# A change to a kernel

A Trainium2 kernel in raw Bass. Each change is traced through the code before it is run; then its result is given, and at the end why.

## The inputs

The reference program's inputs, by name, type and shape:

~~~text
L0_attn_a_x: float32 [8, 1024, 128]
L0_attn_a_Wqkv: float32 [384, 128]
L0_attn_a_bqkv: float32 [384]
L0_attn_a_gq: float32 [128]
L0_attn_a_gk: float32 [128]
L0_attn_a_Wout: float32 [128, 128]
L0_attn_a_bout: float32 [128]
L0_attn_a_gout: float32 [128]
L0_attn_b_time_decay: float32 [128]
L0_attn_b_time_first: float32 [128]
L0_attn_b_time_mix_k: float32 [1, 1, 128]
L0_attn_b_time_mix_v: float32 [1, 1, 128]
L0_attn_b_time_mix_r: float32 [1, 1, 128]
L0_attn_b_Wk: float32 [128, 128]
L0_attn_b_Wv: float32 [128, 128]
L0_attn_b_Wr: float32 [128, 128]
L0_attn_b_Wo: float32 [128, 128]
L0_ffn_Wr: float32 [8, 128]
L0_ffn_br: float32 [8]
L0_ffn_Wl1: float32 [8, 128, 512]
L0_ffn_bl1: float32 [8, 512]
L0_ffn_Wl2: float32 [8, 256, 128]
L0_ffn_bl2: float32 [8, 128]
L0_ffn_biases_N: float32 [8]
~~~

## The kernel

This version passes the check below. Parts that the changes do not touch are left out, as marked.

~~~python
from contextlib import ExitStack
import concourse.bass as bass
from concourse import mybir
F32 = mybir.dt.float32
BF16 = mybir.dt.bfloat16
I32 = mybir.dt.int32
U32 = mybir.dt.uint32
ALU = mybir.AluOpType
ACT = mybir.ActivationFunctionType
AX = mybir.AxisListType
P = 128
BATCH, SEQ, D = 8, 1024, 128
TOKENS = BATCH * SEQ
TPC = 4
CHUNK = TPC * P
HALVES = SEQ // CHUNK
CHUNKS = TOKENS // CHUNK
TILES = TOKENS // P
HEADS, DH = 16, 8
NE, TOPK, HID = 8, 2, 256
HCH = HID // P
REGION = TOKENS + P
STEP = 4
XTILES = -(-(TOKENS * TOPK // P + NE - 1) // STEP) * STEP
LOADED = XTILES + 4
RES_W = D + HEADS
RES_PITCH = 256
LN_EPS, RMS_EPS, LIN_EPS = 1e-5, 1.1920929e-07, 1e-6
NO_PAST = -1e38
B_QKV, B_OUT = 0, 3 * D
B_UP, B_DOWN = B_OUT + D, B_OUT + D + NE * 2 * HID
B_ALL = B_DOWN + NE * D
K_ID, K_TRI, K_BLOCK = 0, P, 2 * P
K_HEAD = 3 * P
K_IOTA = K_HEAD + HEADS
K_REGION = K_IOTA + NE
K_PART = K_REGION + NE
K_TILE = K_PART + 1
K_ALL = K_TILE + LOADED
V_DECAY, V_FIRST, V_MIXK, V_MIXV, V_MIXR = range(5)
def program(nc, x, cosine, sine, consts, w_qkv, w_out, g_qk, g_qk_swapped, g_out, bias_cols, w_router,
            router_rows, w_up, w_down, channel, w_k, w_v, w_r, w_o, out):
    with ExitStack() as ctx:
        def sb(name, shape, dt=F32):
            return ctx.enter_context(nc.sbuf_tensor(name, shape, dt))
        def sem(name):
            return ctx.enter_context(nc.semaphore(name))
        def sem2(name):
            return [sem(f"{name}{c}") for c in range(HALVES)]
        def dram(name, shape, dt=F32):
            return nc.dram_tensor(name, shape, dt).ap()
        x1_dram = dram("x1_dram", [TOKENS, D])
        x3_dram = dram("x3_dram", [TOKENS, D])
        queue_dram = dram("queue_dram", [NE * REGION, D])
        result_dram = dram("result_dram", [XTILES * P, D])
        split_dram = dram("split_dram", [3, B_ALL], BF16)
        k_sb = sb("k_sb", [P, K_ALL])
        wqkv_sb = sb("wqkv_sb", [P, 3 * D])
# ... lines 59 to 66 left out
        expo = sb("expo", [P, 4, CHUNK])
        cos_sb, sin_sb = (expo[:, 2 * i:2 * i + 2, :].rearrange("p a (t d) -> p (a t) d", d=D) for i in range(2))
        ex = sb("ex", [P, 4, CHUNK])
        past, past_j = (ex[0:1, 2 * i:2 * i + 2, :].rearrange("p a n -> p (a n)")[:, 0:(NE - 1) * LOADED].rearrange(
            "p (e t) -> p e t", e=NE - 1) for i in range(2))
        rope_c = sb("rope_c", [P, SEQ // P, 2 * D])
        rope_s = sb("rope_s", [P, SEQ // P, 2 * D])
# ... lines 74 to 87 left out
        wnow_sb = sb("wnow_sb", [P, 3, D])
        wpast_sb = sb("wpast_sb", [P, 3, D])
        wo_sb = sb("wo_sb", [P, D])
        zeros = sb("zeros", [P, D])
        ident = k_sb[:, K_ID:K_ID + P]
        xin = [sb(f"xin{c}", [P, TPC, D]) for c in range(HALVES)]
        xmid = [sb(f"xmid{c}", [P, TPC, D]) for c in range(HALVES)]
        xres = [sb(f"xres{c}", [P, TPC, D]) for c in range(HALVES)]
        hmix = sb("hmix", [P, TPC, D])
        hffn = [sb(f"hffn{c}", [P, TPC, D]) for c in range(HALVES)]
        stats = sb("stats", [P, TPC, 6])
        meanvar = sb("meanvar", [P, TPC, 2])
        deviation = sb("deviation", [P, TPC])
        rstd = sb("rstd", [P, TPC])
# ... lines 102 to 127 left out
        top_f = sb("top_f", [P, TPC, TOPK])
# ... lines 129 to 134 left out
        place_f = sb("place_f", [P, TPC, TOPK])
        place_i = [sb(f"place_i{c}", [P, TPC * TOPK], I32) for c in range(HALVES)]
        score_all = sb("score_all", [P, TILES, NE])
        onehot_all = sb("onehot_all", [P, TILES, TOPK, NE])
        place_all = sb("place_all", [P, TILES, TOPK])
        big = sb("big", [P, TILES, TOPK, NE])
        small_a = sb("small_a", [P, TILES, NE])
        top_all = sb("top_all", [P, TILES])
        gate_w = sb("gate_w", [P, TILES, TOPK])
        gate_sum = sb("gate_sum", [P, TILES])
        gate_all = sb("gate_all", [P, TILES, TOPK])
        back_f = sb("back_f", [P, TILES, TOPK])
        back_all = sb("back_all", [P, TILES, TOPK], I32)
        count = sb("count", [P, NE])
        count_i = sb("count_i", [P, NE], I32)
        ntile_i = sb("ntile_i", [P, NE], I32)
        ntile = sb("ntile", [P, NE])
        cum = sb("cum", [P, NE])
        cum_rows = sb("cum_rows", [P, NE])
        jump = sb("jump", [P, NE])
        shift8 = sb("shift8", [P, NE])
        tail_f = sb("tail_f", [P, NE])
        tail_i = sb("tail_i", [P, NE], I32)
        last_row = sb("last_row", [P, 1])
        expert_f = sb("expert_f", [1, LOADED])
        row_f = sb("row_f", [1, LOADED])
        row_g = sb("row_g", [1, LOADED])
        tile_row = sb("tile_row", [1, LOADED], I32)
        tile_expert = sb("tile_expert", [1, LOADED], I32)
        xtile = [sb(f"xtile{i}", [P, D]) for i in range(4)]
        xtile_t = [sb(f"xtile_t{i}", [P, P]) for i in range(2)]
        silu = [sb(f"silu{i}", [P, HID]) for i in range(2)]
        gated = [sb(f"gated{i}", [P, HID]) for i in range(2)]
        gated_t = [sb(f"gated_t{i}", [P, HID]) for i in range(2)]
        ytile = [sb(f"ytile{i}", [P, D]) for i in range(4)]
        back_i = [sb(f"back_i{c}", [P, TPC * TOPK], I32) for c in range(HALVES)]
        back_x = [sb(f"back_x{c}", [P, TPC * TOPK, D]) for c in range(HALVES)]
        gate = sb("gate", [P, TPC * TOPK])
        hseq = sb("hseq", [P, 1 + SEQ])
# ... lines 174 to 182 left out
        quad = ctx.enter_context(nc.psum_tensor("quad", [P, 4, 512], F32))
        bank = [ctx.enter_context(nc.psum_tensor(f"bank{i}", [P, 512], F32)) for i in range(4, 8)]
        ps_t, ps_vk, ps_out, ps_route = bank
        ps_up = [quad[:, 0, :], quad[:, 1, :]]
        ps_gt = [quad[:, 2, :], quad[:, 3, :]]
        ps_xt = [bank[0], bank[1]]
# ... lines 189 to 194 left out
        ps_out4 = ps_out[:, :].rearrange("p (j n) -> p j n", j=TPC)
        weights_in, rope_in, bias_in, split_out, rows_in = (
            sem("weights_in"), sem("rope_in"), sem("bias_in"), sem("split_out"), sem("rows_in"))
        dve_step, act_step, pool_step = sem("dve_step"), sem("act_step"), sem("pool_step")
        setup_done, split_done, decay_ready = sem("setup_done"), sem("split_done"), sem("decay_ready")
        x_loaded, combined = sem2("x_loaded"), sem("combined")
        x_stored = sem2("x_stored")
# ... lines 202 to 213 left out
        queued = sem2("queued")
        seen_ready, count_ready, tail_ready, tails_queued = (
            sem("seen_ready"), sem("count_ready"), sem("tail_ready"), sem("tails_queued"))
        table_ready, gate_in, gate_exp, back_ready = (
            sem("table_ready"), sem("gate_in"), sem("gate_exp"), sem("back_ready"))
        xtile_in = [sem(f"xtile_in{i}") for i in range(4)]
        xtile_turned, xtilet_ready, up_ready, silu_ready, gated_ready = (
            sem("xtile_turned"), sem("xtilet_ready"), sem("up_ready"), sem("silu_ready"), sem("gated_ready"))
        gated_turned, gatedt_ready, y_ready, ytile_ready = (
            sem("gated_turned"), sem("gatedt_ready"), sem("y_ready"), sem("ytile_ready"))
        y_stored = [sem(f"y_stored{i}") for i in range(4)]
        fetched, place_taken = sem2("fetched"), sem("place_taken")
        kvr_ready, expo_ready, ex_ready, er_ready = sem("kvr_ready"), sem("expo_ready"), sem("ex_ready"), sem("er_ready")
        rwkv_ready, mixed_ready = sem("rwkv_ready"), sem("mixed_ready")
        h3_ready, h3_turned, hseq_ready = sem("h3_ready"), sem("h3_turned"), sem("hseq_ready")
# ... lines 229 to 231 left out
        def rows(dram_ap, chunk):
            return dram_ap[bass.ds(chunk * CHUNK, CHUNK), :].rearrange("(j p) d -> p j d", p=P)
        FIRST, SECOND = 0, 1
        N_TURN, N_UP, N_GATE, N_BACK = XTILES + 3, XTILES + 2, XTILES + 1, XTILES
        SCATTERS = 16 * TPC * TOPK
        WEIGHTS = [(k_sb[:], consts), (wqkv_sb[:], w_qkv), (wout_sb[:], w_out), (wrouter_sb[:], w_router),
# ... lines 238 to 240 left out
        ROPE = [(cos_sb, cosine), (sin_sb, sine), (gqk_sb[:], g_qk), (gqks_sb[:], g_qk_swapped)]
        @block.sync
        def _(sp):
# ... lines 244 to 253 left out
            sp.wait_ge(split_out, 3 * 16)
            sp.wait_ge(setup_done, 1)
            sp.dma_start(bias_rows[0:3, :], split_dram).then_inc(rows_in, 16)
            def residual(b, src, dst, used, done, last):
                for c in range(HALVES):
                    if not last:
                        sp.wait_ge(used, b * HALVES + (done + c + 1))
                        sp.dma_start(xin[c][:], rows(src, b * HALVES + (HALVES + c))).then_inc(x_loaded[c], 16)
                    sp.wait_ge(xres_ready, b * HALVES + (dst[1] + c + 1))
                    sp.dma_start(rows(dst[0], b * HALVES + c), xres[c][:]).then_inc(x_stored[c], 16)
            def experts(f):
                for c in range(HALVES):
                    sp.wait_ge(queued[c], 16 + SCATTERS * BATCH * (f + 1))
                sp.wait_ge(tails_queued, 16 * NE * (f + 1))
                sp.wait_ge(table_ready, f + 1)
                def load(t, i):
                    row = sp.value_load(tile_row[0:1, bass.ds(t, 1)], min_val=0, max_val=NE * REGION - P)
                    sp.dma_start(xtile[i][:], queue_dram[bass.ds(row, P), :]).then_inc(xtile_in[i], 16)
                for t in range(STEP):
                    load(t, t)
                with sp.Fori(0, XTILES // STEP) as n:
                    for i in range(STEP):
                        sp.wait_ge(xtile_turned, n * STEP + (i + 1 + f * N_TURN))
                        load(n * STEP + (i + STEP), i)
                        sp.wait_ge(ytile_ready, n * STEP + (i + 1 + f * N_BACK))
                        sp.dma_start(result_dram[bass.ds(n * (STEP * P) + i * P, P), :], ytile[i][:]).then_inc(y_stored[i], 16)
                sp.wait_ge(xtile_in[STEP - 1], 16 * (LOADED // STEP) * (f + 1))
            with sp.Fori(0, BATCH - 1) as b:
                residual(b, x, (x1_dram, 0), xres_ready, 0, False)
            residual(BATCH - 1, x, (x1_dram, 0), xres_ready, 0, True)
# ... lines 284 to 294 left out
            def final(b, last):
                for c in range(HALVES):
                    sp.wait_ge(combined, b * HALVES + (CHUNKS + c + 1))
                    sp.dma_start(rows(out, b * HALVES + c), xmid[c][:]).then_inc(out_stored[c], 16)
                    if not last:
                        sp.dma_start(xin[c][:], rows(x3_dram, b * HALVES + (HALVES + c))).then_inc(x_loaded[c], 16)
            with sp.Fori(0, BATCH - 1) as b:
                final(b, False)
            final(BATCH - 1, True)
            for c in range(HALVES):
                sp.wait_ge(out_stored[c], 16 * (BATCH + 1))
        @block.gpsimd
        def _(pool):
            def scatter(b, c, f):
                pool.wait_ge(place_ready, b * HALVES + (c + 1 + f * CHUNKS))
                pool.sem_inc(place_taken, 1)
                for j in range(TPC):
                    for k in range(TOPK):
                        m = j * TOPK + k
                        nc.gpsimd.indirect_dma_start(
                            queue_dram, bass.IndirectOffsetOnAxis(ap=place_i[c][:, m:m + 1], axis=0),
                            hffn[c][:, j, :], None).then_inc(queued[c], 16)
            def tails(f):
                pool.wait_ge(tail_ready, f + 1)
                for e in range(NE):
                    nc.gpsimd.indirect_dma_start(
                        queue_dram, bass.IndirectOffsetOnAxis(ap=tail_i[:, e:e + 1], axis=0),
                        zeros[:], None).then_inc(tails_queued, 16)
            def fetch(b, c, f, first=False):
                n = b * HALVES + c
                pool.sem_clear(pool_step)
                if not first:
                    pool.wait_ge(combined, b * HALVES + (c - HALVES + 1 + f * CHUNKS))
                    pool.sem_inc(place_taken, 1)
                nc.gpsimd.tensor_copy(back_i[c][:].rearrange("p (j k) -> p j k", k=TOPK),
                                      back_all[:, bass.ds(n * TPC, TPC), :]).then_inc(pool_step, 1)
                pool.wait_ge(pool_step, 1)
                for m in range(TPC * TOPK):
                    nc.gpsimd.indirect_dma_start(
                        back_x[c][:, m, :], None, result_dram,
                        bass.IndirectOffsetOnAxis(ap=back_i[c][:, m:m + 1], axis=0)).then_inc(fetched[c], 16)
            def results(f):
                pool.wait_ge(back_ready, f + 1)
                for i in range(STEP):
                    pool.wait_ge(y_stored[i], 16 * (N_BACK // STEP * (f + 1) + 1))
                for c in range(HALVES):
                    fetch(0, c, f, first=True)
            pool.wait_ge(setup_done, 1)
            for c in range(HALVES):
                pool.dma_start(queue_dram[bass.ds((c + 1) * REGION - 1, 1), :], zeros[0:1, :]).then_inc(queued[c], 16)
            with pool.Fori(0, BATCH) as b:
                for c in range(HALVES):
                    scatter(b, c, FIRST)
            tails(FIRST)
            results(FIRST)
            with pool.Fori(0, BATCH - 1) as b:
                for c in range(HALVES):
                    fetch(b + 1, c, FIRST)
                    scatter(b, c, SECOND)
            for c in range(HALVES):
                scatter(BATCH - 1, c, SECOND)
            tails(SECOND)
            results(SECOND)
            with pool.Fori(1, BATCH) as b:
                for c in range(HALVES):
                    fetch(b, c, SECOND)
        @block.scalar
        def _(act):
            step = [0]
            def begin():
                act.sem_clear(act_step)
                step[0] = 0
            def settle(ins):
                step[0] += 1
                ins.then_inc(act_step, 1)
                act.wait_ge(act_step, step[0])
# ... lines 371 to 402 left out
            def route(n1):
                deviations(var2_ready, dev2_ready, n1)
                turned(h2_turned, hffn_t[:], h2t_ready, n1)
            def plan(f):
                act.wait_ge(gate_in, f + 1)
                nc.scalar.activation(small_a[:], small_a[:], ACT.Exp).then_inc(gate_exp, 1)
            def experts(f):
                T, U, G, B = f * N_TURN, f * N_UP, f * N_GATE, f * N_BACK
                def turn_x(i, n1):
                    act.wait_ge(xtile_turned, n1)
                    nc.scalar.activation(xtile_t[i][:], ps_xt[i][:, 0:P], ACT.Copy).then_inc(xtilet_ready, 1)
# ... lines 414 to 434 left out
                nc.scalar.activation(e_r, ps_r, ACT.Exp, scale=-1.0).then_inc(er_ready, 1)
                act.wait_ge(expo_ready, n1)
                nc.scalar.activation(ex[:], expo[:], ACT.Exp).then_inc(ex_ready, 1)
            for i in range(STEP):
                act.sem_inc(y_stored[i], 16)
            with act.Fori(0, BATCH) as b:
                begin()
                for c in range(HALVES):
# ... lines 443 to 455 left out
        def _(pe):
            def turn(src):
                for j in range(TPC):
                    last = nc.tensor.transpose(ps_t[:, j * P:(j + 1) * P], src[:, j, :], ident)
                return last
            def bias(dst, column, width, stop):
                return nc.tensor.matmul(dst, ones_bf[:], bias_rows[:, bass.ds(column, width)], start=False, stop=stop)
# ... lines 463 to 515 left out
            def plan(f):
                pe.wait_ge(seen_ready, (f + 1) * CHUNKS)
                nc.tensor.matmul(ps_count, ones_bf[:], seen[:], start=True, stop=True).then_inc(count_ready, 1)
            def experts(f):
                T, G, B = f * N_TURN, f * N_GATE, f * N_BACK
                loads = f * (LOADED // STEP)
                def expert(t):
                    return pe.value_load(tile_expert[0:1, bass.ds(t, 1)], min_val=0, max_val=NE - 1)
                def turn_x(i, nload):
                    pe.wait_ge(xtile_in[i], nload)
                    nc.tensor.transpose(ps_xt[i % 2][:, 0:P], xtile[i][:], ident).then_inc(xtile_turned, 1)
                def up(i, t, n1):
                    e = expert(t)
                    pe.wait_ge(xtilet_ready, n1)
                    nc.tensor.matmul(ps_up[i], xtile_t[i][:], wup_sb[:, bass.ds(e * (2 * HID), 2 * HID)], start=True, stop=False)
                    bias(ps_up[i], e * (2 * HID) + B_UP, 2 * HID, True).then_inc(up_ready, 1)
                def turn_gated(i, n1):
                    pe.wait_ge(gated_ready, n1)
                    for h in range(HCH):
                        last = nc.tensor.transpose(ps_gt[i][:, h * P:(h + 1) * P], gated[i][:, h * P:(h + 1) * P], ident)
                    last.then_inc(gated_turned, 1)
                def down(i, t, n1):
                    e = expert(t)
                    pe.wait_ge(gatedt_ready, n1)
                    for h in range(HCH):
                        nc.tensor.matmul(ps_y[i][:, 0:D], gated_t[i][:, h * P:(h + 1) * P],
                                         wdown_sb[:, bass.ds(e * (HCH * D) + h * D, D)], start=(h == 0), stop=False)
                    bias(ps_y[i][:, 0:D], e * D + B_DOWN, D, True).then_inc(y_ready, 1)
                pe.wait_ge(table_ready, f + 1)
                for t in range(2):
                    turn_x(t, 16 * (1 + loads))
                up(0, 0, 1 + T)
                turn_x(2, 16 * (1 + loads))
                up(1, 1, 2 + T)
                turn_gated(0, 1 + G)
                with pe.Fori(0, XTILES // STEP) as n:
                    for i in range(STEP):
                        turn_x((i + 3) % STEP, (n + ((i + 3) // STEP + 1 + loads)) * 16)
                        up(i % 2, n * STEP + (i + 2), n * STEP + (i + 3 + T))
                        turn_gated((i + 1) % 2, n * STEP + (i + 2 + G))
                        down(i % 2, n * STEP + i, n * STEP + (i + 1 + B))
            def mixing(b, c):
                n1 = b * HALVES + (c + 1)
                pe.wait_ge(h3_ready, n1)
# ... lines 560 to 587 left out
        def _(dve):
            step = [0]
            def begin():
                dve.sem_clear(dve_step)
                step[0] = 0
            def settle(ins):
                step[0] += 1
                ins.then_inc(dve_step, 1)
                dve.wait_ge(dve_step, step[0])
# ... lines 597 to 604 left out
            nc.vector.memset(ones8[:], 1.0)
            nc.vector.memset(ln_eps[:], LN_EPS)
            nc.vector.memset(rms_eps[:], RMS_EPS)
            nc.vector.memset(zeros[:], 0.0)
            nc.vector.memset(hseq[:, 0:1], 0.0)
            nc.vector.memset(top[:, 0:1], NO_PAST)
            nc.vector.memset(num[:, 0:1], 0.0)
            nc.vector.memset(den[:, 0:1], 0.0)
            for c in range(HALVES):
                nc.vector.memset(vpad[c][:], 1.0)
            dve.wait_ge(weights_in, 16 * len(WEIGHTS))
            nc.vector.tensor_copy(tri_bf[:], k_sb[:, K_TRI:K_TRI + P]).then_inc(setup_done, 1)
            dve.wait_ge(rope_in, 16 * len(ROPE))
            for half in range(2):
                cols = slice(half * D, (half + 1) * D)
# ... lines 620 to 628 left out
            def layernorm(src, dst, var, dev, normed, n1):
# ... lines 630 to 635 left out
                dve.wait_ge(dev, n1)
                settle(nc.vector.reciprocal(rstd[:], deviation[:]))
                for j in range(TPC):
                    last = nc.vector.tensor_scalar(dst[:, j, :], src[:, j, :], meanvar[:, j, 0:1], rstd[:, j:j + 1],
                                                   ALU.subtract, ALU.mult)
                last.then_inc(normed, 1)
            def route(b, c, n1, chunk, f):
# ... lines 643 to 645 left out
                settle(nc.vector.tensor_tensor(score[:], ps_score, rows_sb[:, None, 0:NE].to_broadcast([P, TPC, NE]), ALU.add))
                settle(nc.vector.tensor_tensor(biased[:], score[:], rows_sb[:, None, NE:2 * NE].to_broadcast([P, TPC, NE]), ALU.add))
                nc.vector.tensor_copy(score_all[:, bass.ds(chunk * TPC, TPC), :], score[:])
                for j in range(TPC):
                    last = nc.vector.max(top8[:, j, :], biased[:, j, :])
                settle(last)
                for j in range(TPC):
                    last = nc.vector.max_index(top_at[:, j, :], top8[:, j, :], biased[:, j, :])
                settle(last)
                settle(nc.vector.tensor_copy(top_f[:], top_at[:, :, 0:TOPK]))
                settle(nc.vector.tensor_tensor(
                    onehot[:], top_f[:, :, :, None].to_broadcast([P, TPC, TOPK, NE]),
                    k_sb[:, None, None, K_IOTA:K_IOTA + NE].to_broadcast([P, TPC, TOPK, NE]), ALU.is_equal))
                nc.vector.tensor_tensor(member[:], onehot[:, :, 0, :], onehot[:, :, 1, :], ALU.add).then_inc(member_ready, 1)
# ... lines 660 to 664 left out
                settle(nc.vector.tensor_tensor(picked[:], onehot[:], place8[:, :, None, :].to_broadcast([P, TPC, TOPK, NE]), ALU.mult))
                settle(nc.vector.tensor_reduce(place_f[:], picked[:], AX.X, ALU.add))
                nc.vector.tensor_copy(place_i[c][:], place_f[:].rearrange("p j k -> p (j k)")).then_inc(place_ready, 1)
                nc.vector.tensor_copy(place_all[:, bass.ds(chunk * TPC, TPC), :], place_f[:])
            def plan(f):
                begin()
                dve.wait_ge(count_ready, f + 1)
# ... lines 672 to 679 left out
                settle(nc.vector.tensor_tensor_scan(cum[:], ones8[:], ntile[:], 0.0, ALU.mult, ALU.add))
                nc.vector.tensor_scalar(cum_rows[:], cum[:], float(P), None, ALU.mult)
                nc.vector.tensor_scalar(jump[:], ntile[:], -float(P), float(REGION), ALU.mult, ALU.add)
                nc.vector.tensor_scalar(last_row[:], count[:, NE - 1:NE], float((NE - 1) * REGION), None, ALU.add)
                settle(nc.vector.tensor_tensor(shift8[:], cum[:], ntile[:], ALU.subtract))
                settle(nc.vector.scalar_tensor_tensor(shift8[:], shift8[:], float(P), k_sb[:, K_REGION:K_REGION + NE], ALU.mult, ALU.subtract))
                tile_at = k_sb[0:1, K_TILE:K_TILE + LOADED]
                shape = [1, NE - 1, LOADED]
                settle(nc.vector.tensor_tensor(past, tile_at[:, None, :].to_broadcast(shape),
                                               cum_rows[0:1, 0:NE - 1, None].to_broadcast(shape), ALU.is_ge))
                settle(nc.vector.tensor_tensor(past_j, past, jump[0:1, 0:NE - 1, None].to_broadcast(shape), ALU.mult))
                nc.vector.tensor_reduce(expert_f[:], past.rearrange("p e t -> p t e"), AX.X, ALU.add)
                settle(nc.vector.tensor_reduce(row_f[:], past_j.rearrange("p e t -> p t e"), AX.X, ALU.add))
                nc.vector.tensor_copy(tile_expert[:], expert_f[:])
                settle(nc.vector.tensor_tensor(row_g[:], row_f[:], tile_at, ALU.add))
                nc.vector.tensor_scalar(tile_row[:], row_g[:], last_row[0:1, :], None, ALU.min).then_inc(table_ready, 1)
                settle(nc.vector.tensor_tensor(big[:], onehot_all[:], shift8[:, None, None, :].to_broadcast([P, TILES, TOPK, NE]), ALU.mult))
                settle(nc.vector.tensor_reduce(back_f[:], big[:], AX.X, ALU.add))
                nc.vector.tensor_tensor(back_all[:], back_f[:], place_all[:], ALU.add).then_inc(back_ready, 1)
                settle(nc.vector.tensor_reduce(top_all[:], score_all[:], AX.X, ALU.max))
                nc.vector.tensor_tensor(small_a[:], score_all[:], top_all[:, :, None].to_broadcast([P, TILES, NE]), ALU.subtract).then_inc(gate_in, 1)
                dve.wait_ge(gate_exp, f + 1)
# ... lines 702 to 705 left out
                settle(nc.vector.tensor_tensor(gate_all[:], gate_w[:], gate_sum[:, :, None].to_broadcast([P, TILES, TOPK]), ALU.mult))
            def experts(f):
                U, G = f * N_UP, f * N_GATE
                def gate_up(i, n1):
                    dve.wait_ge(silu_ready, n1)
                    nc.vector.tensor_tensor(gated[i][:], silu[i][:], ps_up[i][:, HID:2 * HID], ALU.mult).then_inc(gated_ready, 1)
                def turn(i, n1):
                    dve.wait_ge(gated_turned, n1)
                    nc.vector.tensor_copy(gated_t[i][:], ps_gt[i][:, 0:HID]).then_inc(gatedt_ready, 1)
                gate_up(0, 1 + U)
                with dve.Fori(0, XTILES // STEP) as n:
                    for i in range(STEP):
                        turn(i % 2, n * STEP + (i + 1 + G))
                        gate_up((i + 1) % 2, n * STEP + (i + 2 + U))
            def combine(b, c, f):
                n = b * HALVES + c
                settle(nc.vector.tensor_copy(gate[:].rearrange("p (j k) -> p j k", k=TOPK), gate_all[:, bass.ds(n * TPC, TPC), :]))
                dve.wait_ge(x_loaded[c], (b + (1 + (f + 1) * BATCH)) * 16)
                dve.wait_ge(fetched[c], (b + (1 + f * BATCH)) * SCATTERS)
                if f == SECOND:
                    dve.wait_ge(out_stored[c], (b + 1) * 16)
                for k in range(TOPK):
# ... lines 728 to 833 left out
def kernel(**inputs):
# ... lines 835 to 837 left out
    def wide(v):
        return np.ascontiguousarray(np.broadcast_to(v.reshape(1, -1), (P, v.size)))
    def dense(a):
        return np.ascontiguousarray(a)
# ... lines 842 to 847 left out
    by_feature = lambda t: dense(np.tile(np.repeat(t, 2, axis=1), (1, HEADS)).reshape(SEQ // P, P, D).transpose(1, 0, 2))
    sign = np.tile(np.array([-1.0, 1.0], np.float32), D // 2)
    cosine = by_feature(np.cos(angle).astype(np.float32))
    sine = dense(by_feature(np.sin(angle).astype(np.float32)) * sign)
    consts = np.zeros((P, K_ALL), np.float32)
    part, feature = np.arange(P), np.arange(D)
# ... lines 854 to 858 left out
    consts[:, K_REGION:K_REGION + NE] = np.arange(NE) * REGION
    consts[:, K_PART] = part
    consts[:, K_TILE:K_TILE + LOADED] = np.arange(LOADED) * P
    swap = lambda g: g.reshape(-1, 2)[:, ::-1].reshape(-1)
    biases = np.concatenate([at("bqkv"), at("bout"), ff("bl1").reshape(-1), ff("bl2").reshape(-1)])
    arrays = {
        "x": dense(at("x").reshape(TOKENS, D)),
# ... lines 866 to 878 left out
    args = {name: nc.dram_tensor(name, v.shape, mybir.dt.from_np(v.dtype), kind="ExternalInput").ap()
            for name, v in arrays.items()}
    out = nc.dram_tensor("out", (TOKENS, D), F32, kind="ExternalOutput").ap()
# ... lines 882 to 885 left out
~~~

## The check

Each version is built for the chip and then run in the instruction-level simulator with its race detector on. The run must end, and the outputs must be finite and agree with the reference within bounds. A version can fail by a data race, a semaphore race, a deadlock, NaN or inf, wrong values, a read of memory that it has not written, or a refusal by the build. The simulator fills memory that was never written with NaN and refuses most reads of bytes that still belong to an earlier tile. The race detector takes semaphore waits and drains, with what follows from them, as order. Queue order serves between TensorE's matmuls and transposes, except in the row-tile case below; on another engine it does not order a compute instruction's write after an earlier compute instruction's read, whatever the distance. It also counts as data races, when nothing orders them, two engines on one PSUM bank and 32-partition quadrant, reads included; two matmuls from different row tiles of one tiling mode into one bank and quadrant; and two Pool instructions in which different Q7 cores both read or both write the same 16 partitions, the cores being counted from each operand's start partition. A wait on an engine's compute instruction covers its earlier compute instructions. Most reads of SBUF or PSUM bytes last written under another tensor's name are refused, padding included.

## Change 1, to the kernel above

~~~diff
--- before.py
+++ after.py
@@ -19,10 +19,12 @@
 HEADS, DH = 16, 8
 NE, TOPK, HID = 8, 2, 256
 HCH = HID // P
+ROW_W = D + 2
+NO_RESULT = TOKENS * TOPK
 REGION = TOKENS + P
-STEP = 4
+STEP = 8
 XTILES = -(-(TOKENS * TOPK // P + NE - 1) // STEP) * STEP
-LOADED = XTILES + 4
+LOADED = XTILES + STEP
 RES_W = D + HEADS
 RES_PITCH = 256
 LN_EPS, RMS_EPS, LIN_EPS = 1e-5, 1.1920929e-07, 1e-6
@@ -36,7 +38,8 @@
 K_REGION = K_IOTA + NE
 K_PART = K_REGION + NE
 K_TILE = K_PART + 1
-K_ALL = K_TILE + LOADED
+K_TOKEN = K_TILE + LOADED
+K_ALL = K_TOKEN + TILES
 V_DECAY, V_FIRST, V_MIXK, V_MIXV, V_MIXR = range(5)
 def program(nc, x, cosine, sine, consts, w_qkv, w_out, g_qk, g_qk_swapped, g_out, bias_cols, w_router,
             router_rows, w_up, w_down, channel, w_k, w_v, w_r, w_o, out):
@@ -51,8 +54,8 @@
             return nc.dram_tensor(name, shape, dt).ap()
         x1_dram = dram("x1_dram", [TOKENS, D])
         x3_dram = dram("x3_dram", [TOKENS, D])
-        queue_dram = dram("queue_dram", [NE * REGION, D])
-        result_dram = dram("result_dram", [XTILES * P, D])
+        queue_dram = dram("queue_dram", [NE * REGION, ROW_W])
+        result_dram = dram("result_dram", [NO_RESULT + P + STEP, D])
         split_dram = dram("split_dram", [3, B_ALL], BF16)
         k_sb = sb("k_sb", [P, K_ALL])
         wqkv_sb = sb("wqkv_sb", [P, 3 * D])
@@ -67,7 +70,7 @@
         expo = sb("expo", [P, 4, CHUNK])
         cos_sb, sin_sb = (expo[:, 2 * i:2 * i + 2, :].rearrange("p a (t d) -> p (a t) d", d=D) for i in range(2))
         ex = sb("ex", [P, 4, CHUNK])
-        past, past_j = (ex[0:1, 2 * i:2 * i + 2, :].rearrange("p a n -> p (a n)")[:, 0:(NE - 1) * LOADED].rearrange(
+        past, past_j = (ex[:, 2 * i:2 * i + 2, :].rearrange("p a n -> p (a n)")[:, 0:(NE - 1) * LOADED].rearrange(
             "p (e t) -> p e t", e=NE - 1) for i in range(2))
         rope_c = sb("rope_c", [P, SEQ // P, 2 * D])
         rope_s = sb("rope_s", [P, SEQ // P, 2 * D])
@@ -88,13 +91,13 @@
         wnow_sb = sb("wnow_sb", [P, 3, D])
         wpast_sb = sb("wpast_sb", [P, 3, D])
         wo_sb = sb("wo_sb", [P, D])
-        zeros = sb("zeros", [P, D])
+        tail_rows = sb("tail_rows", [P, ROW_W])
         ident = k_sb[:, K_ID:K_ID + P]
         xin = [sb(f"xin{c}", [P, TPC, D]) for c in range(HALVES)]
         xmid = [sb(f"xmid{c}", [P, TPC, D]) for c in range(HALVES)]
         xres = [sb(f"xres{c}", [P, TPC, D]) for c in range(HALVES)]
         hmix = sb("hmix", [P, TPC, D])
-        hffn = [sb(f"hffn{c}", [P, TPC, D]) for c in range(HALVES)]
+        hffn = [sb(f"hffn{c}", [P, TPC, ROW_W]) for c in range(HALVES)]
         stats = sb("stats", [P, TPC, 6])
         meanvar = sb("meanvar", [P, TPC, 2])
         deviation = sb("deviation", [P, TPC])
@@ -136,15 +139,12 @@
         place_i = [sb(f"place_i{c}", [P, TPC * TOPK], I32) for c in range(HALVES)]
         score_all = sb("score_all", [P, TILES, NE])
         onehot_all = sb("onehot_all", [P, TILES, TOPK, NE])
-        place_all = sb("place_all", [P, TILES, TOPK])
         big = sb("big", [P, TILES, TOPK, NE])
         small_a = sb("small_a", [P, TILES, NE])
         top_all = sb("top_all", [P, TILES])
         gate_w = sb("gate_w", [P, TILES, TOPK])
         gate_sum = sb("gate_sum", [P, TILES])
         gate_all = sb("gate_all", [P, TILES, TOPK])
-        back_f = sb("back_f", [P, TILES, TOPK])
-        back_all = sb("back_all", [P, TILES, TOPK], I32)
         count = sb("count", [P, NE])
         count_i = sb("count_i", [P, NE], I32)
         ntile_i = sb("ntile_i", [P, NE], I32)
@@ -152,22 +152,21 @@
         cum = sb("cum", [P, NE])
         cum_rows = sb("cum_rows", [P, NE])
         jump = sb("jump", [P, NE])
-        shift8 = sb("shift8", [P, NE])
         tail_f = sb("tail_f", [P, NE])
         tail_i = sb("tail_i", [P, NE], I32)
         last_row = sb("last_row", [P, 1])
-        expert_f = sb("expert_f", [1, LOADED])
+        expert_all = sb("expert_all", [P, LOADED])
         row_f = sb("row_f", [1, LOADED])
         row_g = sb("row_g", [1, LOADED])
         tile_row = sb("tile_row", [1, LOADED], I32)
         tile_expert = sb("tile_expert", [1, LOADED], I32)
-        xtile = [sb(f"xtile{i}", [P, D]) for i in range(4)]
+        xtile = [sb(f"xtile{i}", [P, ROW_W]) for i in range(STEP)]
+        result_row = [sb(f"result_row{i}", [P, 1], I32) for i in range(STEP)]
         xtile_t = [sb(f"xtile_t{i}", [P, P]) for i in range(2)]
         silu = [sb(f"silu{i}", [P, HID]) for i in range(2)]
         gated = [sb(f"gated{i}", [P, HID]) for i in range(2)]
         gated_t = [sb(f"gated_t{i}", [P, HID]) for i in range(2)]
-        ytile = [sb(f"ytile{i}", [P, D]) for i in range(4)]
-        back_i = [sb(f"back_i{c}", [P, TPC * TOPK], I32) for c in range(HALVES)]
+        ytile = [sb(f"ytile{i}", [P, D]) for i in range(STEP)]
         back_x = [sb(f"back_x{c}", [P, TPC * TOPK, D]) for c in range(HALVES)]
         gate = sb("gate", [P, TPC * TOPK])
         hseq = sb("hseq", [P, 1 + SEQ])
@@ -195,7 +194,7 @@
         ps_out4 = ps_out[:, :].rearrange("p (j n) -> p j n", j=TPC)
         weights_in, rope_in, bias_in, split_out, rows_in = (
             sem("weights_in"), sem("rope_in"), sem("bias_in"), sem("split_out"), sem("rows_in"))
-        dve_step, act_step, pool_step = sem("dve_step"), sem("act_step"), sem("pool_step")
+        dve_step, act_step = sem("dve_step"), sem("act_step")
         setup_done, split_done, decay_ready = sem("setup_done"), sem("split_done"), sem("decay_ready")
         x_loaded, combined = sem2("x_loaded"), sem("combined")
         x_stored = sem2("x_stored")
@@ -214,15 +213,14 @@
         queued = sem2("queued")
         seen_ready, count_ready, tail_ready, tails_queued = (
             sem("seen_ready"), sem("count_ready"), sem("tail_ready"), sem("tails_queued"))
-        table_ready, gate_in, gate_exp, back_ready = (
-            sem("table_ready"), sem("gate_in"), sem("gate_exp"), sem("back_ready"))
-        xtile_in = [sem(f"xtile_in{i}") for i in range(4)]
+        table_ready, gate_in, gate_exp = sem("table_ready"), sem("gate_in"), sem("gate_exp")
+        xtile_in = [sem(f"xtile_in{i}") for i in range(STEP)]
         xtile_turned, xtilet_ready, up_ready, silu_ready, gated_ready = (
             sem("xtile_turned"), sem("xtilet_ready"), sem("up_ready"), sem("silu_ready"), sem("gated_ready"))
         gated_turned, gatedt_ready, y_ready, ytile_ready = (
             sem("gated_turned"), sem("gatedt_ready"), sem("y_ready"), sem("ytile_ready"))
-        y_stored = [sem(f"y_stored{i}") for i in range(4)]
-        fetched, place_taken = sem2("fetched"), sem("place_taken")
+        y_stored = [sem(f"y_stored{i}") for i in range(STEP)]
+        results_in, place_taken = sem2("results_in"), sem("place_taken")
         kvr_ready, expo_ready, ex_ready, er_ready = sem("kvr_ready"), sem("expo_ready"), sem("ex_ready"), sem("er_ready")
         rwkv_ready, mixed_ready = sem("rwkv_ready"), sem("mixed_ready")
         h3_ready, h3_turned, hseq_ready = sem("h3_ready"), sem("h3_turned"), sem("hseq_ready")
@@ -254,11 +252,17 @@
             sp.wait_ge(split_out, 3 * 16)
             sp.wait_ge(setup_done, 1)
             sp.dma_start(bias_rows[0:3, :], split_dram).then_inc(rows_in, 16)
+            def load_results(chunk, c):
+                rows_of = result_dram[bass.ds(chunk * (CHUNK * TOPK), CHUNK * TOPK), :]
+                sp.dma_start(back_x[c][:].rearrange("p (j k) d -> p j k d", k=TOPK),
+                             rows_of.rearrange("(j p k) d -> p j k d", p=P, k=TOPK)).then_inc(results_in[c], 16)
             def residual(b, src, dst, used, done, last):
                 for c in range(HALVES):
                     if not last:
                         sp.wait_ge(used, b * HALVES + (done + c + 1))
                         sp.dma_start(xin[c][:], rows(src, b * HALVES + (HALVES + c))).then_inc(x_loaded[c], 16)
+                        if src is x1_dram:
+                            load_results(b * HALVES + (HALVES + c), c)
                     sp.wait_ge(xres_ready, b * HALVES + (dst[1] + c + 1))
                     sp.dma_start(rows(dst[0], b * HALVES + c), xres[c][:]).then_inc(x_stored[c], 16)
             def experts(f):
@@ -273,11 +277,13 @@
                     load(t, t)
                 with sp.Fori(0, XTILES // STEP) as n:
                     for i in range(STEP):
-                        sp.wait_ge(xtile_turned, n * STEP + (i + 1 + f * N_TURN))
+                        sp.wait_ge(gated_ready, n * STEP + (i + 1 + f * N_GATE))
                         load(n * STEP + (i + STEP), i)
-                        sp.wait_ge(ytile_ready, n * STEP + (i + 1 + f * N_BACK))
-                        sp.dma_start(result_dram[bass.ds(n * (STEP * P) + i * P, P), :], ytile[i][:]).then_inc(y_stored[i], 16)
-                sp.wait_ge(xtile_in[STEP - 1], 16 * (LOADED // STEP) * (f + 1))
+                for i in range(STEP):
+                    sp.wait_ge(xtile_in[i], 16 * (LOADED // STEP) * (f + 1))
+                    sp.wait_ge(y_stored[i], 16 * (N_BACK // STEP * (f + 1) + 1))
+                for c in range(HALVES):
+                    load_results(c, c)
             with sp.Fori(0, BATCH - 1) as b:
                 residual(b, x, (x1_dram, 0), xres_ready, 0, False)
             residual(BATCH - 1, x, (x1_dram, 0), xres_ready, 0, True)
@@ -298,6 +304,7 @@
                     sp.dma_start(rows(out, b * HALVES + c), xmid[c][:]).then_inc(out_stored[c], 16)
                     if not last:
                         sp.dma_start(xin[c][:], rows(x3_dram, b * HALVES + (HALVES + c))).then_inc(x_loaded[c], 16)
+                        load_results(b * HALVES + (HALVES + c), c)
             with sp.Fori(0, BATCH - 1) as b:
                 final(b, False)
             final(BATCH - 1, True)
@@ -319,45 +326,30 @@
                 for e in range(NE):
                     nc.gpsimd.indirect_dma_start(
                         queue_dram, bass.IndirectOffsetOnAxis(ap=tail_i[:, e:e + 1], axis=0),
-                        zeros[:], None).then_inc(tails_queued, 16)
-            def fetch(b, c, f, first=False):
-                n = b * HALVES + c
-                pool.sem_clear(pool_step)
-                if not first:
-                    pool.wait_ge(combined, b * HALVES + (c - HALVES + 1 + f * CHUNKS))
-                    pool.sem_inc(place_taken, 1)
-                nc.gpsimd.tensor_copy(back_i[c][:].rearrange("p (j k) -> p j k", k=TOPK),
-                                      back_all[:, bass.ds(n * TPC, TPC), :]).then_inc(pool_step, 1)
-                pool.wait_ge(pool_step, 1)
-                for m in range(TPC * TOPK):
-                    nc.gpsimd.indirect_dma_start(
-                        back_x[c][:, m, :], None, result_dram,
-                        bass.IndirectOffsetOnAxis(ap=back_i[c][:, m:m + 1], axis=0)).then_inc(fetched[c], 16)
-            def results(f):
-                pool.wait_ge(back_ready, f + 1)
-                for i in range(STEP):
-                    pool.wait_ge(y_stored[i], 16 * (N_BACK // STEP * (f + 1) + 1))
-                for c in range(HALVES):
-                    fetch(0, c, f, first=True)
+                        tail_rows[:], None).then_inc(tails_queued, 16)
+            def experts(f):
+                with pool.Fori(0, XTILES // STEP) as n:
+                    for i in range(STEP):
+                        pool.wait_ge(ytile_ready, n * STEP + (i + 1 + f * N_BACK))
+                        pool.sem_inc(place_taken, 1)
+                        nc.gpsimd.indirect_dma_start(
+                            result_dram, bass.IndirectOffsetOnAxis(ap=result_row[i][:, 0:1], axis=0),
+                            ytile[i][:], None, bounds_check=NO_RESULT - 1, oob_is_err=False).then_inc(y_stored[i], 16)
             pool.wait_ge(setup_done, 1)
             for c in range(HALVES):
-                pool.dma_start(queue_dram[bass.ds((c + 1) * REGION - 1, 1), :], zeros[0:1, :]).then_inc(queued[c], 16)
+                pool.dma_start(queue_dram[bass.ds((c + 1) * REGION - 1, 1), :], tail_rows[0:1, :]).then_inc(queued[c], 16)
+            for i in range(STEP):
+                pool.dma_start(result_dram[bass.ds(NO_RESULT + P + i, 1), :], tail_rows[0:1, 0:D]).then_inc(y_stored[i], 16)
             with pool.Fori(0, BATCH) as b:
                 for c in range(HALVES):
                     scatter(b, c, FIRST)
             tails(FIRST)
-            results(FIRST)
-            with pool.Fori(0, BATCH - 1) as b:
-                for c in range(HALVES):
-                    fetch(b + 1, c, FIRST)
+            experts(FIRST)
+            with pool.Fori(0, BATCH) as b:
+                for c in range(HALVES):
                     scatter(b, c, SECOND)
-            for c in range(HALVES):
-                scatter(BATCH - 1, c, SECOND)
             tails(SECOND)
-            results(SECOND)
-            with pool.Fori(1, BATCH) as b:
-                for c in range(HALVES):
-                    fetch(b, c, SECOND)
+            experts(SECOND)
         @block.scalar
         def _(act):
             step = [0]
@@ -435,8 +427,6 @@
                 nc.scalar.activation(e_r, ps_r, ACT.Exp, scale=-1.0).then_inc(er_ready, 1)
                 act.wait_ge(expo_ready, n1)
                 nc.scalar.activation(ex[:], expo[:], ACT.Exp).then_inc(ex_ready, 1)
-            for i in range(STEP):
-                act.sem_inc(y_stored[i], 16)
             with act.Fori(0, BATCH) as b:
                 begin()
                 for c in range(HALVES):
@@ -456,7 +446,7 @@
         def _(pe):
             def turn(src):
                 for j in range(TPC):
-                    last = nc.tensor.transpose(ps_t[:, j * P:(j + 1) * P], src[:, j, :], ident)
+                    last = nc.tensor.transpose(ps_t[:, j * P:(j + 1) * P], src[:, j, 0:D], ident)
                 return last
             def bias(dst, column, width, stop):
                 return nc.tensor.matmul(dst, ones_bf[:], bias_rows[:, bass.ds(column, width)], start=False, stop=stop)
@@ -523,9 +513,8 @@
                     return pe.value_load(tile_expert[0:1, bass.ds(t, 1)], min_val=0, max_val=NE - 1)
                 def turn_x(i, nload):
                     pe.wait_ge(xtile_in[i], nload)
-                    nc.tensor.transpose(ps_xt[i % 2][:, 0:P], xtile[i][:], ident).then_inc(xtile_turned, 1)
-                def up(i, t, n1):
-                    e = expert(t)
+                    nc.tensor.transpose(ps_xt[i % 2][:, 0:P], xtile[i][:, 0:D], ident).then_inc(xtile_turned, 1)
+                def up(i, e, n1):
                     pe.wait_ge(xtilet_ready, n1)
                     nc.tensor.matmul(ps_up[i], xtile_t[i][:], wup_sb[:, bass.ds(e * (2 * HID), 2 * HID)], start=True, stop=False)
                     bias(ps_up[i], e * (2 * HID) + B_UP, 2 * HID, True).then_inc(up_ready, 1)
@@ -534,8 +523,7 @@
                     for h in range(HCH):
                         last = nc.tensor.transpose(ps_gt[i][:, h * P:(h + 1) * P], gated[i][:, h * P:(h + 1) * P], ident)
                     last.then_inc(gated_turned, 1)
-                def down(i, t, n1):
-                    e = expert(t)
+                def down(i, e, n1):
                     pe.wait_ge(gatedt_ready, n1)
                     for h in range(HCH):
                         nc.tensor.matmul(ps_y[i][:, 0:D], gated_t[i][:, h * P:(h + 1) * P],
@@ -544,16 +532,18 @@
                 pe.wait_ge(table_ready, f + 1)
                 for t in range(2):
                     turn_x(t, 16 * (1 + loads))
-                up(0, 0, 1 + T)
+                up(0, expert(0), 1 + T)
                 turn_x(2, 16 * (1 + loads))
-                up(1, 1, 2 + T)
+                up(1, expert(1), 2 + T)
                 turn_gated(0, 1 + G)
                 with pe.Fori(0, XTILES // STEP) as n:
+                    e = [expert(n * STEP + t) for t in range(2)]
                     for i in range(STEP):
+                        e.append(expert(n * STEP + (i + 2)))
                         turn_x((i + 3) % STEP, (n + ((i + 3) // STEP + 1 + loads)) * 16)
-                        up(i % 2, n * STEP + (i + 2), n * STEP + (i + 3 + T))
+                        up(i % 2, e[i + 2], n * STEP + (i + 3 + T))
                         turn_gated((i + 1) % 2, n * STEP + (i + 2 + G))
-                        down(i % 2, n * STEP + i, n * STEP + (i + 1 + B))
+                        down(i % 2, e[i], n * STEP + (i + 1 + B))
             def mixing(b, c):
                 n1 = b * HALVES + (c + 1)
                 pe.wait_ge(h3_ready, n1)
@@ -605,7 +595,8 @@
             nc.vector.memset(ones8[:], 1.0)
             nc.vector.memset(ln_eps[:], LN_EPS)
             nc.vector.memset(rms_eps[:], RMS_EPS)
-            nc.vector.memset(zeros[:], 0.0)
+            nc.vector.memset(tail_rows[:, 0:D], 0.0)
+            nc.vector.memset(tail_rows[:, D + 1:ROW_W], -1.0)
             nc.vector.memset(hseq[:, 0:1], 0.0)
             nc.vector.memset(top[:, 0:1], NO_PAST)
             nc.vector.memset(num[:, 0:1], 0.0)
@@ -613,6 +604,7 @@
             for c in range(HALVES):
                 nc.vector.memset(vpad[c][:], 1.0)
             dve.wait_ge(weights_in, 16 * len(WEIGHTS))
+            nc.vector.tensor_scalar(tail_rows[:, D:D + 1], k_sb[:, K_PART:K_PART + 1], float(NO_RESULT), None, ALU.add)
             nc.vector.tensor_copy(tri_bf[:], k_sb[:, K_TRI:K_TRI + P]).then_inc(setup_done, 1)
             dve.wait_ge(rope_in, 16 * len(ROPE))
             for half in range(2):
@@ -636,7 +628,7 @@
                 dve.wait_ge(dev, n1)
                 settle(nc.vector.reciprocal(rstd[:], deviation[:]))
                 for j in range(TPC):
-                    last = nc.vector.tensor_scalar(dst[:, j, :], src[:, j, :], meanvar[:, j, 0:1], rstd[:, j:j + 1],
+                    last = nc.vector.tensor_scalar(dst[:, j, 0:D], src[:, j, :], meanvar[:, j, 0:1], rstd[:, j:j + 1],
                                                    ALU.subtract, ALU.mult)
                 last.then_inc(normed, 1)
             def route(b, c, n1, chunk, f):
@@ -646,6 +638,7 @@
                 settle(nc.vector.tensor_tensor(score[:], ps_score, rows_sb[:, None, 0:NE].to_broadcast([P, TPC, NE]), ALU.add))
                 settle(nc.vector.tensor_tensor(biased[:], score[:], rows_sb[:, None, NE:2 * NE].to_broadcast([P, TPC, NE]), ALU.add))
                 nc.vector.tensor_copy(score_all[:, bass.ds(chunk * TPC, TPC), :], score[:])
+                nc.vector.tensor_copy(hffn[c][:, :, D], k_sb[:, bass.ds(chunk * TPC + K_TOKEN, TPC)])
                 for j in range(TPC):
                     last = nc.vector.max(top8[:, j, :], biased[:, j, :])
                 settle(last)
@@ -653,6 +646,7 @@
                     last = nc.vector.max_index(top_at[:, j, :], top8[:, j, :], biased[:, j, :])
                 settle(last)
                 settle(nc.vector.tensor_copy(top_f[:], top_at[:, :, 0:TOPK]))
+                nc.vector.tensor_copy(hffn[c][:, :, D + 1], top_f[:, :, 1])
                 settle(nc.vector.tensor_tensor(
                     onehot[:], top_f[:, :, :, None].to_broadcast([P, TPC, TOPK, NE]),
                     k_sb[:, None, None, K_IOTA:K_IOTA + NE].to_broadcast([P, TPC, TOPK, NE]), ALU.is_equal))
@@ -665,7 +659,6 @@
                 settle(nc.vector.tensor_tensor(picked[:], onehot[:], place8[:, :, None, :].to_broadcast([P, TPC, TOPK, NE]), ALU.mult))
                 settle(nc.vector.tensor_reduce(place_f[:], picked[:], AX.X, ALU.add))
                 nc.vector.tensor_copy(place_i[c][:], place_f[:].rearrange("p j k -> p (j k)")).then_inc(place_ready, 1)
-                nc.vector.tensor_copy(place_all[:, bass.ds(chunk * TPC, TPC), :], place_f[:])
             def plan(f):
                 begin()
                 dve.wait_ge(count_ready, f + 1)
@@ -680,22 +673,17 @@
                 settle(nc.vector.tensor_tensor_scan(cum[:], ones8[:], ntile[:], 0.0, ALU.mult, ALU.add))
                 nc.vector.tensor_scalar(cum_rows[:], cum[:], float(P), None, ALU.mult)
                 nc.vector.tensor_scalar(jump[:], ntile[:], -float(P), float(REGION), ALU.mult, ALU.add)
-                nc.vector.tensor_scalar(last_row[:], count[:, NE - 1:NE], float((NE - 1) * REGION), None, ALU.add)
-                settle(nc.vector.tensor_tensor(shift8[:], cum[:], ntile[:], ALU.subtract))
-                settle(nc.vector.scalar_tensor_tensor(shift8[:], shift8[:], float(P), k_sb[:, K_REGION:K_REGION + NE], ALU.mult, ALU.subtract))
-                tile_at = k_sb[0:1, K_TILE:K_TILE + LOADED]
-                shape = [1, NE - 1, LOADED]
+                settle(nc.vector.tensor_scalar(last_row[:], count[:, NE - 1:NE], float((NE - 1) * REGION), None, ALU.add))
+                tile_at = k_sb[:, K_TILE:K_TILE + LOADED]
+                shape = [P, NE - 1, LOADED]
                 settle(nc.vector.tensor_tensor(past, tile_at[:, None, :].to_broadcast(shape),
-                                               cum_rows[0:1, 0:NE - 1, None].to_broadcast(shape), ALU.is_ge))
-                settle(nc.vector.tensor_tensor(past_j, past, jump[0:1, 0:NE - 1, None].to_broadcast(shape), ALU.mult))
-                nc.vector.tensor_reduce(expert_f[:], past.rearrange("p e t -> p t e"), AX.X, ALU.add)
-                settle(nc.vector.tensor_reduce(row_f[:], past_j.rearrange("p e t -> p t e"), AX.X, ALU.add))
-                nc.vector.tensor_copy(tile_expert[:], expert_f[:])
-                settle(nc.vector.tensor_tensor(row_g[:], row_f[:], tile_at, ALU.add))
+                                               cum_rows[:, 0:NE - 1, None].to_broadcast(shape), ALU.is_ge))
+                settle(nc.vector.tensor_tensor(past_j[0:1], past[0:1], jump[0:1, 0:NE - 1, None].to_broadcast([1, NE - 1, LOADED]), ALU.mult))
+                nc.vector.tensor_reduce(expert_all[:], past.rearrange("p e t -> p t e"), AX.X, ALU.add)
+                settle(nc.vector.tensor_reduce(row_f[:], past_j[0:1].rearrange("p e t -> p t e"), AX.X, ALU.add))
+                nc.vector.tensor_copy(tile_expert[:], expert_all[0:1, :])
+                settle(nc.vector.tensor_tensor(row_g[:], row_f[:], tile_at[0:1], ALU.add))
                 nc.vector.tensor_scalar(tile_row[:], row_g[:], last_row[0:1, :], None, ALU.min).then_inc(table_ready, 1)
-                settle(nc.vector.tensor_tensor(big[:], onehot_all[:], shift8[:, None, None, :].to_broadcast([P, TILES, TOPK, NE]), ALU.mult))
-                settle(nc.vector.tensor_reduce(back_f[:], big[:], AX.X, ALU.add))
-                nc.vector.tensor_tensor(back_all[:], back_f[:], place_all[:], ALU.add).then_inc(back_ready, 1)
                 settle(nc.vector.tensor_reduce(top_all[:], score_all[:], AX.X, ALU.max))
                 nc.vector.tensor_tensor(small_a[:], score_all[:], top_all[:, :, None].to_broadcast([P, TILES, NE]), ALU.subtract).then_inc(gate_in, 1)
                 dve.wait_ge(gate_exp, f + 1)
@@ -706,22 +694,29 @@
                 settle(nc.vector.tensor_tensor(gate_all[:], gate_w[:], gate_sum[:, :, None].to_broadcast([P, TILES, TOPK]), ALU.mult))
             def experts(f):
                 U, G = f * N_UP, f * N_GATE
+                def place(i, t, n):
+                    dve.wait_ge(xtile_in[i], (n + (1 + f * (LOADED // STEP))) * 16)
+                    dve.wait_ge(y_stored[i], (n + (1 + f * (N_BACK // STEP))) * 16)
+                    nc.vector.scalar_tensor_tensor(result_row[i][:], xtile[i][:, D + 1:ROW_W], expert_all[:, bass.ds(t, 1)],
+                                                   xtile[i][:, D:D + 1], ALU.is_equal, ALU.add)
                 def gate_up(i, n1):
                     dve.wait_ge(silu_ready, n1)
                     nc.vector.tensor_tensor(gated[i][:], silu[i][:], ps_up[i][:, HID:2 * HID], ALU.mult).then_inc(gated_ready, 1)
                 def turn(i, n1):
                     dve.wait_ge(gated_turned, n1)
                     nc.vector.tensor_copy(gated_t[i][:], ps_gt[i][:, 0:HID]).then_inc(gatedt_ready, 1)
+                place(0, 0, 0)
                 gate_up(0, 1 + U)
                 with dve.Fori(0, XTILES // STEP) as n:
                     for i in range(STEP):
                         turn(i % 2, n * STEP + (i + 1 + G))
+                        place((i + 1) % STEP, n * STEP + (i + 1), n + (i + 1) // STEP)
                         gate_up((i + 1) % 2, n * STEP + (i + 2 + U))
             def combine(b, c, f):
                 n = b * HALVES + c
                 settle(nc.vector.tensor_copy(gate[:].rearrange("p (j k) -> p j k", k=TOPK), gate_all[:, bass.ds(n * TPC, TPC), :]))
                 dve.wait_ge(x_loaded[c], (b + (1 + (f + 1) * BATCH)) * 16)
-                dve.wait_ge(fetched[c], (b + (1 + f * BATCH)) * SCATTERS)
+                dve.wait_ge(results_in[c], (b + (1 + f * BATCH)) * 16)
                 if f == SECOND:
                     dve.wait_ge(out_stored[c], (b + 1) * 16)
                 for k in range(TOPK):
@@ -859,6 +854,7 @@
     consts[:, K_REGION:K_REGION + NE] = np.arange(NE) * REGION
     consts[:, K_PART] = part
     consts[:, K_TILE:K_TILE + LOADED] = np.arange(LOADED) * P
+    consts[:, K_TOKEN:K_TOKEN + TILES] = (np.arange(TILES)[None, :] * P + part[:, None]) * TOPK
     swap = lambda g: g.reshape(-1, 2)[:, ::-1].reshape(-1)
     biases = np.concatenate([at("bqkv"), at("bout"), ff("bl1").reshape(-1), ff("bl2").reshape(-1)])
     arrays = {
~~~

### Trace

**1. The hunks in order.**
- Constants: `STEP` 4→8, `LOADED`=`XTILES + STEP`, `ROW_W`=130, `NO_RESULT`=16384, `K_TOKEN` columns.
- `queue_dram` rows widen to 130; `result_dram` gets 16520 rows.
- `past`/`past_j` span all partitions; `zeros` becomes `tail_rows`; `hffn` is 130 wide.
- `place_all`, `back_f`, `back_all`, `back_i`, `shift8`, `pool_step`, `fetched` and `back_ready` go. `expert_all`, `result_row` and `results_in` arrive. `xtile`, `ytile` and their semaphores become eight.
- SP: `load_results`; reload waits on `gated_ready`; the result store leaves SP.
- Pool: fetch is replaced by a scatter into `result_dram`, and dummy DMAs prime `y_stored`.
- ACT: priming increments go.
- PE: columns `0:D`, experts kept in list `e`.
- DVE: row metadata, shortened `plan`, `place`, wait on `results_in`.
- Host: `K_TOKEN` values.

**2. Sizes.** 8192*2/128 + 7 = 135, so `XTILES` = 136 and `LOADED` = 144. `N_TURN, N_UP, N_GATE, N_BACK` = 139, 138, 137, 136. `LOADED // STEP` = 18 and `N_BACK // STEP` = 17, both exact. `past` needs 7*144 = 1008 elements of 1024. Known growth of the SBUF tensors' own sizes is under 3 KiB per partition net; the total cannot be formed because allocations are left out.

**3. Queue row contents.** Are columns D and D+1 written before the scatter? `hffn[c][:, :, D]` gets (tile*128+p)*2 and `hffn[c][:, :, D + 1]` gets `top_f[:, :, 1]`, which was settled. Both precede the copy carrying `place_ready`, and Pool waits for that. An overwrite of the previous scatter's source would need the `queued` wait that already protects the layernorm's write of `hffn`; that line is left out. Both new writes follow the layernorm in dataflow, since the scores come from `hffn`.

**4. Tail rows.** Columns 0:D are 0, D+1 is -1, D is 16384+p. All precede the copy that increments `setup_done`, and `weights_in` covers `K_PART`. Pool waits `setup_done` before using them. A last tile starts at or before the count and ends at most 127 rows past it; `tails` writes 128 rows there. Tiles past the end start at `last_row`, entirely tail rows. No queue byte read is unwritten.

**5. Result index.** `place` computes (second expert == tile expert) + 2*token, the first choice giving k=0 and the second k=1, in line with `gate_all`. Tail rows give 16384..16511, above the inclusive bound 16383, and with `oob_is_err=False` they are dropped. Valid rows are unique and every one of 16384 is written once. Dummy rows are 16512..16519, inside 16520. Concurrent scatters to distinct rows of one DRAM tensor therefore do not touch the same bytes. Integers this small are exact in fp32.

**6. `place` counts, f=0.** Tile 0: `xtile_in[0]` ≥ 16 and `y_stored[0]` ≥ 16, the latter from Pool's dummy. Tile 8, from n=0, i=7: n argument 1, both ≥ 32; load 2 was issued after `gated_ready` ≥ 1, and store 1 follows `ytile_ready` ≥ 1. Tile 68, slot 4, n=8: 144 for both, nine loads and dummy plus eight stores. Tile 136, slot 0, n=17: 288, made by 18 loads and by dummy plus 17 stores, the last being tile 128's. Tile 128's down sits in n=16, i=0, well before, so no circular wait.
For f=1 tile 0 needs 19*16 and 18*16, which fits.

**7. Does reloading `xtile[i]` overtake a reader?** SP waits `gated_ready` ≥ t+1. On DVE `place(t)` precedes `gate_up(t)`, so that wait covers it. The PE transpose of t precedes `xtilet_ready`, `up`, `silu_ready` and `gate_up(t)`. Closed by `sp.wait_ge(gated_ready, ...)`. PE waits on the same loads come before that chain too, so no increment can satisfy an older wait.

**8. Phase boundary.** Slots 3..7 hold tiles 139..143, not consumed. SP waits every `xtile_in[i]` ≥ 288, so the next phase's load is ordered after them. Slots 0..2 were read by PE transposes 136..138, issued before down(135), whose result reaches SP through `y_stored[7]`. DVE's tile 136 read precedes `table_ready` of the next phase. Closed.

**9. `result_row[i]` and `ytile[i]`.** `place(t)` completes before `gated_ready`, then PE, DVE turn, PE down and `ytile_ready` follow; Pool waits for the last. Reuse at t+8 waits `y_stored[i]`. The ACT write of `ytile[i]` is in left-out lines, so its wait cannot be quoted. Removed `act.sem_inc` primed 16 per slot; Pool's dummy gives 16 again. The Trainium skill's DMA page says only the full 16 proves landing and that two DMAs sharing one semaphore are hazardous. Here the slot's first scatter needs DVE's full wait of 16 through step 6's chain, so the two never overlap.

**10. Reading results.** SP waits all eight `y_stored` ≥ 16*18*(1), or 16*35 in the second phase, matching dummy plus 34 stores. Chunk loads map row (j p k) to `back_x[c][p, j*2+k]`, the same formula as `K_TOKEN`. Per phase each half gets 1+7 loads; `combine` waits (b+1+8f)*16. Final reloads follow `combined`. The residual call with `x1_dram` is left out, so its `used` semaphore is not seen. The source's k and d dims are contiguous, leaving three strides.

**11. PE list.** At n=16, e runs over tiles 128..137, inside 144. `up` uses i+2, `down` uses i. i=5 turns slot 0 with 16*(n+2): its load needs only `gated_ready` ≥ 8n+1, earlier than i=5. No deadlock.

**12. `plan`.** `last_row` is now settled, covering `cum_rows` and `jump`. `expert_all` precedes the settled `row_f` reduce, and the copy to `tile_expert` precedes settled `row_g`. Removed `big` products fed only removed outputs. Partitions 1..127 of `ex` are newly written, but the same columns of partition 0 were already subject to the same orders.

**13. Operand legality.** `scalar_tensor_tensor` takes a pointer scalar at a register offset, fp32 [P,1], all SBUF starting at partition 0, so no quadrant mismatch. The skill's Vector page permits [P,1] scalars; it does not say whether a register-held offset is allowed there. Pool's scatter touches only SBUF and DRAM. This scalar remains the main build doubt.

**14. Weighing.** No printed line leads to a failure. The riskiest access is the reload of `xtile[i]` while DVE reads its metadata, closed by the `gated_ready` wait after `place`. Residual doubt lies in the dynamic scalar, SBUF space and left-out waits. The forecast is a pass.

Verdict before the run: it passes the check (chance of passing: 75 in 100).

### Result

The version passed the check.

## Why change 1 passed

A near version failed with a data race:

~~~text
RaceCondition: Single-core race (core 0)
WRITE(result_dram) without proper synchronization with prior op WRITE(result_dram) that updates y_stored4 to 256, but this WRITE only waited on y_stored4 >= 240. Both are SDMA packets (numbered per (queue, engine) ring, over the whole run, in the order their producers registered them): prior is packet #262 on SWDGE queue 0 (qPoolDynamic) engine 2; current is packet #263 on SWDGE queue 0 (qPoolDynamic) engine 8: different SDMA engines of one queue, and nothing but a waited semaphore orders packets across engines. Remedy: wait the earlier DMA's semaphore before issuing the later one, or keep eve [cut]
[cut]
~~~

From that version to this one:

~~~diff
--- before.py
+++ after.py
@@ -335,5 +335,5 @@
                         nc.gpsimd.indirect_dma_start(
                             result_dram, bass.IndirectOffsetOnAxis(ap=result_row[i][:, 0:1], axis=0),
-                            ytile[i][:], None).then_inc(y_stored[i], 16)
+                            ytile[i][:], None, bounds_check=NO_RESULT - 1, oob_is_err=False).then_inc(y_stored[i], 16)
             pool.wait_ge(setup_done, 1)
             for c in range(HALVES):
~~~

Padding was the weak point. Every padding row carries `float(NO_RESULT)` plus its partition in `tail_rows`, so its result index lies in 16384 to 16511, whichever tile holds it. Copies of the same row of `tail_rows` in two tiles name the same row of `result_dram`, whatever partitions of the tiles they land in. Pool issues each scatter after `ytile_ready` alone, and each slot has its own `y_stored[i]`, so neighbouring scatters may be in flight together. `bounds_check=NO_RESULT - 1, oob_is_err=False` drops those rows. What remains is one write to each of rows 0 to 16383.

The near version lacks only those arguments. Its message shows a write to `result_dram` that raises `y_stored4` to 256. That is the priming 16 plus fifteen stores, hence tile 14*8+4 = 116 of the first phase. The later write was covered only to 240, the value `place` awaited for tile 116: (14+1)*16. The message does not name the later tile; it is likely one shortly after, sharing padding rows.

The rule is in the message, and the DMA page agrees: across engines only a waited semaphore orders packets. No printed line reads rows from `NO_RESULT` up, so the near version's race probably spoils no output on a chip (not run).

The trace in hindsight. The forecast was right. Step 5 decided it: padding indices 16384 to 16511 lie above 16383 and are dropped, leaving distinct rows. Step 6's 144 and 288, step 8's tiles 139 to 143, step 10's 18 and 35, and step 2's growth (2984 bytes, of the tensors' own sizes) all hold. Step 14 ranks the `xtile[i]` reload as riskiest; the near run points instead at the access that step 5 had closed. Steps 3, 9 and 10 rested partly on left-out lines: the `queued` wait, the ACT write of `ytile[i]`, and the residual call. The pass settles, for build and simulator, the register-offset scalar of step 13, the SBUF space, and those waits.

To carry over. When indirect scatters from several slots run with one semaphore per slot, check whether padding rows of different tiles share a destination, and whether a bounds check drops them or a wait orders the scatters.
